# A change to a kernel

A Trainium2 kernel in Tile. Each change is traced through the code before it is run; then its result is given, and at the end why.

## The inputs

From the reference program:

~~~python
kernel_name = 'mk_gnn_preln_d1_gnn_r16_14283c'
_drawn_inputs = setup_inputs
def setup_inputs(seed: int=0):
    np.random.seed(seed)
    _w = jnp.asarray
    def _rec_inputs():
        import jax
        import jax.numpy as jnp
        _gk = jax.random.key(seed)
        x = -0.000202 + 1 * jax.random.normal(jax.random.fold_in(_gk, 1), (6250, 128), jnp.float32)
        src = jax.random.randint(jax.random.fold_in(_gk, 2), (200000,), 0, 6250, jnp.int32)
        dst = jnp.minimum((6250 * jax.random.uniform(jax.random.fold_in(_gk, 3), (200000,)) ** 2.0).astype(jnp.int32), 99999)
        _o = jnp.argsort(dst, stable=True)
        src = src[_o]
        dst = dst[_o]
        return (x, src, dst)
    x, src, dst = _rec_inputs()
    def _L0_gnn_setup():
        import jax, jax.numpy as jnp
        import numpy as np
        N = 3125
        E = 50000
        DIN = 128
        H = 256
        DOUT = 128
        NEG_SLOPE = 0.01
        def _lin(key, din, dout):
            return jax.random.normal(key, (din, dout), jnp.float32) * (1.0 / np.sqrt(din))
        def _sage_conv(x, src, dst, Wl, bl, Wr):
            agg = jax.ops.segment_max(x[src], dst, num_segments=x.shape[0])
            agg = jnp.where(jnp.isfinite(agg), agg, 0.0)
            return agg @ Wl + bl + x @ Wr
        key = jax.random.key(seed)
        ks = jax.random.split(key, 10)
        return {'x': jax.random.normal(ks[0], (N, DIN), jnp.float32), 'edge_index': jax.random.randint(ks[1], (2, E), 0, N, dtype=jnp.int64), 'Wl1': _lin(ks[2], DIN, H), 'bl1': jnp.zeros((H,), jnp.float32), 'Wr1': _lin(ks[3], DIN, H), 'Wl2': _lin(ks[4], H, H), 'bl2': jnp.zeros((H,), jnp.float32), 'Wr2': _lin(ks[5], H, H), 'Wl3': _lin(ks[6], H, DOUT), 'bl3': jnp.zeros((DOUT,), jnp.float32), 'Wr3': _lin(ks[7], H, DOUT)}
    _L0_gnn_all = _L0_gnn_setup()
    _L0_gnn_in = {k: v for k, v in _L0_gnn_all.items() if k in ('Wl1', 'bl1', 'Wr1', 'Wl2', 'bl2', 'Wr2', 'Wl3', 'bl3', 'Wr3')}
    del _L0_gnn_all
    return {'x': x, 'src': src, 'dst': dst, 'L0_gnn_Wl1': _L0_gnn_in['Wl1'], 'L0_gnn_bl1': _L0_gnn_in['bl1'], 'L0_gnn_Wr1': _L0_gnn_in['Wr1'], 'L0_gnn_Wl2': _L0_gnn_in['Wl2'], 'L0_gnn_bl2': _L0_gnn_in['bl2'], 'L0_gnn_Wr2': _L0_gnn_in['Wr2'], 'L0_gnn_Wl3': _L0_gnn_in['Wl3'], 'L0_gnn_bl3': _L0_gnn_in['bl3'], 'L0_gnn_Wr3': _L0_gnn_in['Wr3']}
def setup_inputs(seed=0):
    import zlib
    import numpy as np
    out = dict(_drawn_inputs(seed))
    spreads = {'L0_gnn_bl1': (0.0, 0.27), 'L0_gnn_bl2': (0.0, 0.1), 'L0_gnn_bl3': (0.0, 0.285)}
    factors = {}
    for name, (base, spread) in spreads.items():
        noise = np.random.default_rng([zlib.crc32(name.encode()), seed]).standard_normal(out[name].shape)
        drawn = base * np.exp(spread * noise) if base else spread * noise
        out[name] = jnp.asarray(drawn.astype(out[name].dtype))
    for name, factor in factors.items():
        out[name] = (out[name] * factor).astype(out[name].dtype)
    return out
~~~

## The kernel

This version passes the check below. Parts that the changes do not touch are left out, as marked.

~~~python
import itertools
from contextlib import ExitStack
import concourse.bass as bass
import concourse.tile as tile
from concourse import mybir
from concourse._compat import with_exitstack
from concourse.masks import make_identity
F32 = mybir.dt.float32
F32R = mybir.dt.float32r
BF16 = mybir.dt.bfloat16
I32 = mybir.dt.int32
I16 = mybir.dt.int16
U8 = mybir.dt.uint8
AF = mybir.ActivationFunctionType
OP = mybir.AluOpType
AX = mybir.AxisListType
P = 128
# ... lines 18 to 21 left out
T = 1573
# ... lines 23 to 26 left out
VT, NV = 3, 8
# ... lines 28 to 35 left out
NEAR, FIRST, HI = 20, 30, 11
LISTED = 0
NP = NEAR - LISTED
# ... lines 39 to 44 left out
EARLY = 44
@with_exitstack
def kernel_body(ctx: ExitStack, tc: tile.TileContext, x, src, dst,
                    Wl1, bl1, Wr1, Wl2, bl2, Wr2, Wl3, bl3, Wr3, out):
    nc = tc.nc
    N, D = x.shape
    (E,) = src.shape
    H = Wl1.shape[1]
    assert D == P and H == 2 * P and Wl3.shape[1] == D
    NT = -(-N // R)
    NG = NT // 2
    TAIL = N - (NT - 1) * R
    assert NT == 50 and 2 * P <= 256
    FULL = E // T
    REST = E - FULL * T
    assert FULL == P - 1 and 0 < REST and E + P <= P * T
    assert E % (WINS * WIN) == 0
# ... lines 62 to 65 left out
    assert NT * P <= NONE < LEAF and LEAF + NT * P < PAST < 1 << 15
    WIDE = list(range(VT, HI))
    NARROW = list(range(FIRST, NT)) + list(range(HI, FIRST))
    NW, NN = len(WIDE), len(NARROW)
    GROUPS = (
        [("n", i) for i in range(NP)],
        [("w", NW + v) for v in range(NV)],
        [("n", i) for i in range(NEAR, NN)],
        [("w", i) for i in range(NW)],
    )
    EXTRA = [("x", v) for v in range(NV)]
    PLANES = [units + (EXTRA if k == 1 else []) for k, units in enumerate(GROUPS)]
    NK, XK = len(GROUPS), len(GROUPS)
    LISTS = ([("n", i) for i in range(NEAR)],) + GROUPS[1:] + (EXTRA[XL:],)
    def tile_of(u):
        w, i = u
        return NARROW[i] if w == "n" else WIDE[i] if i < NW else None
    TILES = [[tile_of(u) for u in units] for units in LISTS]
    NL = len(LISTS)
    assert all(len(CAPS[k]) == len(LISTS[k]) and CAPS[k][0] <= FOLDS[k][0] <= FOLDS[k][1] < DEEP[k] for k in range(NL))
    dram = ctx.enter_context(tc.tile_pool(name="dram", bufs=1, space=bass.MemoryType.DRAM))
    const = ctx.enter_context(tc.tile_pool(name="const", bufs=1))
# ... lines 88 to 95 left out
    XB = 10
# ... lines 97 to 107 left out
    joined = {f: dram.tile([NV * P + 1, f], F32, name=f"joined{f}") for f in (D, H)}
# ... lines 109 to 115 left out
    assert TILES[0][-1] == NT - 1 and KEPT < P
# ... lines 117 to 135 left out
    first = setup.enter_context(tc.tile_pool(name="first", bufs=1))
    samples = first.tile([NS, WINS], I32, name="samples")
    nc.sync.dma_start(samples, dst.rearrange("(p k w) -> p k w", k=WINS, w=WIN)[:, :, 0])
    srci = first.tile([P, T], I32, tag="ends", name="srci")
    nc.vector.memset(srci[96:, REST:], 0)
    def lanes(q, t_sb, a, parts):
        for p0, p1 in parts:
            q.dma_start(t_sb[p0:p1, :], a[p0 * T : p1 * T].rearrange("(p t) -> p t", t=T))
    lanes(nc.scalar, srci, src, ((96, 112), (112, FULL)))
    nc.scalar.dma_start(srci[FULL:, :REST], src[FULL * T :].rearrange("(o t) -> o t", o=1))
    lanes(nc.sync, srci, src, ((0, 96),))
    iota_f = const.tile([P, P], F32, name="iota_f")
    nc.gpsimd.iota(iota_f, pattern=[[1, P]], base=0, channel_multiplier=0,
                   allow_small_or_imprecise_dtypes=True)
    part_f = const.tile([P, 1], F32, name="part_f")
    nc.gpsimd.iota(part_f, pattern=[[0, 1]], base=0, channel_multiplier=1,
                   allow_small_or_imprecise_dtypes=True)
    part_i = first.tile([P, 1], I32, name="part_i")
    nc.gpsimd.iota(part_i, pattern=[[0, 1]], base=0, channel_multiplier=1)
    windows = dst.rearrange("(a b) -> a b", b=WIN)
    idle = first.tile([P, WIN], I32, tag="win_d", name="idle", bufs=6)
    nc.gpsimd.indirect_dma_start(
        out=idle, out_offset=None, in_=windows, in_offset=bass.IndirectOffsetOnAxis(ap=part_i, axis=0)
    )
    node_f = first.tile([P, NT], F32, name="node_f")
    nc.gpsimd.iota(node_f, pattern=[[R, NT]], base=0, channel_multiplier=1,
                   allow_small_or_imprecise_dtypes=True)
    ident = const.tile([P, P], F32, name="ident")
# ... lines 164 to 171 stand in the diff
    nc.vector.memset(eps, EPS)
    floor = const.tile([1, H], F32, name="floor")
    nc.vector.memset(floor, -BIG)
    zeros = const.tile([1, H], F32, name="zeros")
    nc.vector.memset(zeros, 0.0)
    one = const.tile([P, 1], I32, name="one")
    nc.vector.memset(one, 1 << 7)
    hTb = [first.tile([P, XB, P], F32, tag=f"hTb{i}", name=f"hTb{i}") for i in range(2)]
    for t in hTb:
        nc.vector.memset(t[:, :, R:], 0.0)
    xs = [first.tile([P, XB, D], F32, tag=f"xs{i}", name=f"xs{i}") for i in range(NT // XB)]
    nc.vector.memset(xs[-1][:, XB - 1, :], 0.0)
    before = const.tile([P, P], F32, name="before")
    nc.vector.tensor_scalar(before, iota_f, part_f, None, op0=OP.is_gt)
    def load_x(b):
        a0, b1 = b * XB, min((b + 1) * XB, NT - 1)
        if b1 < (b + 1) * XB:
            nc.sync.dma_start(xs[b][:TAIL, XB - 1, :], x[(NT - 1) * R :, :])
        v = x[a0 * R : b1 * R, :].rearrange("(a b) d -> b a d", b=R)
        for p0, p1 in ((0, 96), (96, 112), (112, R)):
            nc.sync.dma_start(xs[b][p0:p1, : b1 - a0, :], v[p0:p1, :, :])
    BLOCKS = list(range(NT // XB - 1, -1, -1))
    for b in BLOCKS:
        load_x(b)
    s_t = first.tile([NS, WINS], I32, name="s_t")
# ... lines 197 to 203 left out
    nc.vector.tensor_tensor(
        is_r, iota_f[:NS, None, :].to_broadcast([NS, WINS, P]), s_r[:, :, None].to_broadcast([NS, WINS, P]), op=OP.is_equal
    )
    is_c = first.tile([NS, WINS, NT], BF16, name="is_c")
    nc.vector.tensor_tensor(
        is_c, iota_f[:NS, None, :NT].to_broadcast([NS, WINS, NT]), s_c[:, :, None].to_broadcast([NS, WINS, NT]), op=OP.is_equal
# ... lines 210 to 225 left out
    win_i = first.tile([P, NT], I32, name="win_i")
    nc.vector.tensor_copy(win_i, win_f)
    nc.vector.tensor_scalar(node_f, node_f, -0.5, None, op0=OP.add)
    c_i = first.tile([P, T], I32, tag="c_i", name="c_i")
# ... lines 230 to 233 left out
    nc.vector.tensor_scalar(c_i, srci, float((NT - 1) * R), float(LEAF), op0=OP.is_ge, op1=OP.mult)
# ... lines 235 to 237 left out
    dsti = first.tile([P, T], I32, tag="ends", name="dsti")
# ... lines 239 to 241 left out
    used = const.tile([P, 1], F32, name="used")
    nc.vector.tensor_scalar(used, part_f, float(R), None, op0=OP.is_lt)
    slope = const.tile([P, 1], F32, name="slope")
    nc.vector.tensor_scalar(slope, used, SLOPE, None, op0=OP.mult)
    cap = const.tile([P, 1], F32, name="cap")
    nc.vector.tensor_scalar(cap, used, 2.0, -1.0, op0=OP.mult, op1=OP.add)
    nc.vector.tensor_scalar(cap, cap, BIG, None, op0=OP.mult)
    low = const.tile([P, 1], F32, name="low")
# ... lines 250 to 254 left out
    def ln_stats(b):
        st = first.tile([P, XB, 6], F32, tag="st", name="st", bufs=2)
        mv[b] = first.tile([P, XB, 2], F32, tag="mv", name="mv", bufs=2)
        for i in range(XB):
            nc.vector.bn_stats(st[:R, i, :], xs[b][:R, i, :])
# ... lines 260 to 270 left out
    def ln_rows(b):
        ln_factors(b)
        for i in range(XB):
            nc.vector.tensor_scalar(
                hs[b % 2][:R, i, :], xs[b][:R, i, :], rstd[b][:R, i : i + 1], nm[b][:R, i : i + 1],
# ... lines 276 to 285 left out
    def ln_rows_relu(b):
        for i in range(XB):
            nc.scalar.activation(
                hs[b % 2][:R, i, :], xs[b][:R, i, :], AF.Relu, bias=nm[b][:R, i : i + 1], scale=rstd[b][:R, i : i + 1]
# ... lines 290 to 307 left out
    at_i = edge.tile([P, NT], I32, name="at_i")
    count_n = edge.tile([P, NT], F32, name="count_n")
    next_m = first.tile([P, P], F32, name="next_m")
    nc.vector.tensor_scalar(next_m, iota_f, part_f, -1.0, op0=OP.subtract, op1=OP.is_equal)
    sums_w = first.tile([P, NT], F32, name="sums_w")
    def window(c):
        win_d = first.tile([P, WIN], I32, tag="win_d", name="win_d", bufs=6)
# ... lines 315 to 331 left out
    rows_n = edge.tile([P, NN, WINDOW[1]], I16, name="rows_n")
    rows_w = edge.tile([P, NW + NV, 2 * CUT], I16, name="rows_w")
    rows_x = edge.tile([P, NV, CUT], I16, name="rows_x")
    pos_i = edge.tile([P, NV], I32, name="pos_i")
    rem = edge.tile([P, NV], F32, name="rem")
    def row(u):
        w, i = u
        if w == "n":
            n = WINDOW[i >= NEAR]
            o, at = rows_n[:, i, :n], at_i[:, NARROW[i] : NARROW[i] + 1]
        elif i < NW:
            o, at = rows_w[:, i, :], at_i[:, WIDE[i] : WIDE[i] + 1]
        else:
            o, at = rows_w[:, i, :CUT], pos_i[:, i - NW : i - NW + 1]
        nc.gpsimd.indirect_dma_start(
            out=o, out_offset=None, in_=singly, in_offset=bass.IndirectOffsetOnAxis(ap=at, axis=0)
        )
    over = keep.tile([P, 9], F32, name="over")
    bad = keep.tile([P, 2], F32, name="bad")
    def sorted_check():
        shift = first.tile([P, P], F32, name="shift")
        nc.vector.tensor_scalar(shift, iota_f, part_f, 1.0, op0=OP.subtract, op1=OP.is_equal)
        ends_n = first.tile([P, 2], F32, name="ends_n")
        nc.vector.tensor_scalar(ends_n[:, 0:1], dsti[:, T - 1 :], 1.0, None, op0=OP.add)
        nc.vector.tensor_scalar(ends_n[:, 1:2], dsti[:, 0:1], 1.0, None, op0=OP.add)
        last_p = psum.tile([P, 1], F32, tag="t", bufs=2, name="last_p")
        nc.tensor.matmul(last_p, shift, ends_n[:, 0:1], start=True, stop=True)
        falls = first.tile([P, T], F32, tag="c_i", name="falls")
        nc.vector.tensor_tensor(falls[:, 1:], dsti[:, 1:], dsti[:, : T - 1], op=OP.is_lt)
        nc.vector.reduce_sum(bad[:, 1:2], falls[:, 1:], axis=AX.X)
# ... lines 362 to 400 stand in the diff
        nc.vector.tensor_copy(ab[:, :, 2], each)
# ... lines 402 to 411 stand in the diff
                nc.tensor.matmul(
# ... lines 413 to 431 stand in the diff
        nc.vector.tensor_tensor(rem, of_p[:, :, 1], by_row, op=OP.subtract)
        nc.vector.tensor_tensor(rem, of_p[:, :, 2], rem, op=OP.min)
        nc.vector.tensor_scalar(
# ... lines 435 to 445 stand in the diff
        k = w.shape[0] // P
        t = pool.tile([P, k, w.shape[1]], F32, name=name)
        nc.sync.dma_start(t, w.rearrange("(k p) f -> p k f", p=P))
        return t
    def load_b(b, name, pool):
        t = pool.tile([1, b.shape[0]], F32, name=name)
        nc.sync.dma_start(t, b.rearrange("(o f) -> o f", o=1))
        return t
    wr, wl, bias, bias3 = [], [], [], []
    def load_layer(i, keep_in, pool):
        wr.append(load_w((Wr1, Wr2, Wr3)[i], f"wr{i + 1}", keep_in))
        wl.append(load_w((Wl1, Wl2, Wl3)[i], f"wl{i + 1}", keep_in))
    def split_bias(i, keep_in, pool):
        b = bias[i]
        FO = b.shape[1]
        rest = pool.tile([1, H], F32, tag="rest", name="rest")
        b3 = pool.tile([1, 3, H], BF16, tag="b_parts", name="b_parts", bufs=3)
        nc.vector.tensor_copy(b3[:, 0, :FO], b)
        nc.vector.tensor_sub(rest[:, :FO], b, b3[:, 0, :FO])
        nc.vector.tensor_copy(b3[:, 1, :FO], rest[:, :FO])
        nc.vector.tensor_sub(b3[:, 2, :FO], rest[:, :FO], b3[:, 1, :FO])
        t = keep_in.tile([3, FO], BF16, name=f"bias3_{i}")
        for k in range(3):
            nc.sync.dma_start(t[k : k + 1, :], b3[:, k, :FO])
        bias3.append(t)
    HALF = FIRST + NP // 2
    ORDER = list(range(FIRST, HALF)) + list(range(VT)) + list(range(HALF, NT)) + list(range(VT, FIRST))[::-1]
    offd = const.tile([P, P], F32, name="offd")
    ident_b = const.tile([P, P], BF16, name="ident_b")
    upto = const.tile([P, P], F32, name="upto")
    def more_consts():
        nc.vector.tensor_sub(offd, ones, ident)
        nc.vector.tensor_copy(ident_b, ident)
        nc.vector.tensor_scalar(upto, iota_f, part_f, None, op0=OP.is_ge)
    more_consts()
    turn_w = iter(ORDER)
    def some(n):
        for c in itertools.islice(turn_w, n):
# ... lines 484 to 488 left out
    for d in (32, 64, 96):
        moved[d] = const.tile([P, P], F32, name=f"moved{d}")
    end_i = [keep.tile([P, len(LISTS[k])], I32, name=f"end_i{k}") for k in range(NL)]
    picked = [edge.tile([P, len(LISTS[k]), DEEP[k]], I16, name=f"picked{k}") for k in range(NL)]
    to_i = [edge.tile([P, len(LISTS[k])], I32, name=f"to_i{k}") for k in range(NL)]
# ... lines 494 to 496 left out
    down = [const.tile([P, DEEP[k] + 1], F32, name=f"down{k}") for k in range(NL)]
    lim = [const.tile([P, DEEP[k]], F32, name=f"lim{k}") for k in range(NL)]
    def list_consts():
        for d in (32, 64, 96):
            nc.vector.tensor_scalar(moved[d], iota_f, part_f, float(d), op0=OP.subtract, op1=OP.is_equal)
        for k in range(NL):
# ... lines 503 to 509 left out
            for n, g in itertools.groupby(range(m), key=lambda i: most[i]):
# ... lines 511 to 514 left out
    def rows_of(us):
        w, i = us[0]
        assert [u for u in us] == [(w, i + j) for j in range(len(us))]
        return {"n": rows_n, "w": rows_w, "x": rows_x}[w][:, i : i + len(us), :]
    def count_of(us):
        w, i = us[0]
        if w == "w" and i >= NW:
            return rem[:, i - NW : i - NW + len(us)]
        c = (NARROW if w == "n" else WIDE)[i]
        return count_n[:, c : c + len(us)]
    def width_of(us):
        w, i = us[0]
        ns = {WINDOW[j >= NEAR] if w == "n" else 2 * CUT if w == "w" and j < NW else CUT for w, j in us}
# ... lines 528 to 536 left out
    def mask_rows(us, S):
# ... lines 538 to 540 left out
        nc.vector.tensor_tensor(
            past, iota_f[:, None, :W].to_broadcast([P, n, W]), count_of(us)[:, :, None].to_broadcast([P, n, W]),
            op=OP.is_ge,
        )
        nc.vector.scalar_tensor_tensor(r[:, :, :W], past, float(PAST), r[:, :, :W], op0=OP.mult, op1=OP.max)
    def flag_rows(us, S):
# ... lines 547 to 549 left out
        J = CUT if wide else CB if us[0][1] >= NEAR else CN
        b = S(3, I32, n, J)
        if wide:
            ri, g, o, seen = (S(i, I32, n, J) for i in (0, 1, 2, 1))
# ... lines 554 to 562 left out
        else:
            g, seen = (S(i, I32, n, J) for i in (1, 1))
# ... lines 565 to 570 left out
        if wide and us[0][1] >= NW:
            c, seen = S(1, I32, n, J), S(2, I32, n, J)
# ... lines 573 to 576 left out
            x = rows_of([("x", i - NW) for _, i in us])
            nc.vector.tensor_scalar(f, b, 0.0, float(PAST), op0=OP.is_equal, op1=OP.mult)
# ... lines 579 to 584 left out
        if W > J:
            nc.vector.tensor_scalar(f[:, :, J:], r[:, :, J:W], float(NONE), float(LEAF), op0=OP.is_lt, op1=OP.mult)
            nc.vector.tensor_tensor(r[:, :, J:W], r[:, :, J:W], f[:, :, J:], op=OP.add)
    def pick_rows(k, i0, us, S):
        n, W, most = len(us), width_of(us), DEEP[k]
        w, u = us[0]
        m = min(most, LESS[max(q for q in LESS if q[0] == w and q[1] <= u)]) if w == "n" or w == "w" and u < NW else most
        base = float(0 if w == "x" else LEAF)
        whole = S(0, F32, n, W)
        nc.vector.scalar_tensor_tensor(
            whole, rows_of(us)[:, :, :W], float(PAST), rows_of(us)[:, :, :W], op0=OP.is_lt, op1=OP.mult
# ... lines 596 to 607 left out
        nc.vector.tensor_scalar(there, top, max(base, 1.0), None, op0=OP.is_ge)
        left = left_n[k][:, i0 : i0 + n]
        nc.vector.reduce_sum(left, there, axis=AX.X)
        if m < most:
            nc.vector.memset(picked[k][:, i0 : i0 + n, m:], 0)
            full = S(0, F32, n, 1)[:, :, 0]
            nc.vector.tensor_scalar(full, left, float(m), float(most - m), op0=OP.is_ge, op1=OP.mult)
            nc.vector.tensor_add(left, left, full)
    def rank_rows(k, S, pool):
        n, V = len(LISTS[k]), DEEP[k] + 1
        eq, run = S(0, F32, V, n), S(2, F32, V, n)
        nc.vector.tensor_tensor(
            eq, down[k][:, :, None].to_broadcast([P, V, n]), left_n[k][:, None, :].to_broadcast([P, V, n]), op=OP.is_equal
# ... lines 621 to 637 left out
        at_r = pool.tile([P, len(LISTS[0])], I32, tag="rank_i", name="rank_i")
        nc.vector.tensor_scalar(at_r[:, :n], at[:, :n], -1.0, None, op0=OP.add)
        lo = pool.tile([P, len(LISTS[0])], I32, tag="rank_lo", name="rank_lo")
# ... lines 641 to 645 left out
        has = pool.tile([P, len(LISTS[0])], F32, tag="rank_h", name="rank_h")
        nc.vector.tensor_scalar(has[:, :n], left_n[k], 0.0, None, op0=OP.is_gt)
        nc.vector.scalar_tensor_tensor(at[:, :n], to_i[k], -float(n * P), has[:, :n], op0=OP.add, op1=OP.mult)
        i = 0
        while i < n:
            w, j = LISTS[k][i]
            us = [(w, j)]
            while i + len(us) < n and LISTS[k][i + len(us)] == (w, j + len(us)) and not (w == "w" and j + len(us) == NW):
                us.append((w, j + len(us)))
            if w != "x" and not (w == "w" and j >= NW):
                nc.vector.tensor_scalar(has[:, : len(us)], count_of(us), 0.0, None, op0=OP.is_le)
                nc.vector.tensor_add(at[:, i : i + len(us)], at[:, i : i + len(us)], has[:, : len(us)])
# ... lines 658 to 667 left out
    def place(k, us, S, at):
# ... lines 669 to 671 left out
        nc.vector.tensor_tensor(
            hot, iota_f[:, None, :].to_broadcast([P, n, P]), lane_f[:, of, None].to_broadcast([P, n, P]), op=OP.is_equal
        )
        for q, (o, m) in enumerate(RAGGED[k]):
            nc.vector.scalar_tensor_tensor(
                data[:, :, o : o + m], block_f[:, of, None].to_broadcast([P, n, m]), float(q), picked[k][:, of, :m],
                op0=OP.is_equal, op1=OP.mult,
# ... lines 679 to 702 left out
    def window_check():
        for i, (c0, c1, n) in enumerate(
            ((FIRST, NT, WINDOW[0]), (HI, FIRST, WINDOW[1]), (VT, HI, 2 * CUT))
        ):
            t = made.tile([P, NT], F32, name="past_window")
            nc.vector.tensor_scalar(t[:, : c1 - c0], count_n[:, c0:c1], float(n), None, op0=OP.is_gt)
            nc.vector.reduce_sum(over[:, 5 + i : 6 + i], t[:, : c1 - c0], axis=AX.X)
# ... lines 710 to 725 left out
    def lookups(us, least, s, pool, tags=("v", "v8")):
# ... lines 727 to 729 left out
        nc.vector.scalar_tensor_tensor(v, least, float(P if wide else 2 * P), least, op0=OP.is_lt, op1=OP.mult)
# ... lines 731 to 734 left out
        while i < n:
            k = next(k for k, units in enumerate(PLANES) if us[i] in units)
# ... lines 737 to 749 left out
    assert NG % BATCH == 0
# ... lines 751 to 773 left out
    ln_root(3)
    some(6)
    ln_rows(4)
    places(FIRST, HALF)
    for i in range(half):
        row(("n", i))
    places(0, VT)
    some(5)
    ln_relu(4)
    ln_rows(3)
    ln_stats(2)
    some(5)
    ln_turn(4)
    ln_root(2)
    ln_halves(4)
    ln_relu(3)
    ln_rows(2)
    ln_stats(1)
    ln_root(1)
    mask_rows(L0[:half], S_first)
    flag_rows(L0[:half], S_first)
    places(HALF, NT)
    for i in range(half, NEAR):
        row(("n", i))
    some(6)
# ... lines 799 to 804 stand in the diff
    ln_stats(0)
    ln_root(0)
    some(6)
    ln_turn(2)
    ln_rows_relu(1)
    ln_halves(2)
    ln_factors(0)
    some(6)
    ln_turn(1)
    ln_rows_relu(0)
    mask_rows(L0[half:NP], S_first)
    flag_rows(L0[half:NP], S_first)
    ln_halves(1)
    pick_rows(0, half, L0[half:NP], S_first)
    some(NT)
    ln_turn(0)
    least = first.tile([P, NP, NG], I16, name="least_a")
    for g0 in range(0, NG, BATCH):
        expand(L0[:half], CN, g0, 0, least[:, :half, :], S_first)
    for g0 in range(0, NG, BATCH):
        expand(L0[half:NP], CN, g0, 0, least[:, half:, :], S_first)
# ... lines 826 to 832 stand in the diff
        split_bias(i, const, first)
    for layer in range(3):
        nc.sync.dma_start(tables[layer][0:1, :], floor[:, : widths[layer]])
    for (f, k), s in best.items():
        n = len(LISTS[k]) * P
        nc.sync.dma_start(s[n : n + 1, :], floor[:, :f])
# ... lines 839 to 848 stand in the diff
        hT_p = psum.tile([P, K, P], F32, tag="t", bufs=2, name="hT_p")
        for k in range(K):
            nc.tensor.transpose(hT_p[:, k, :], h[:, k * P : (k + 1) * P], ident)
        hT = hTs[a % len(hTs)]
        nc.scalar.copy(hT[:, :K, :R], hT_p[:, :, :R])
        later_on(1, lambda: nc.sync.dma_start(across[layer][a, :, :], hT[:, :K, :].rearrange("p k f -> p (k f)")))
        if a == NT - 1:
            return None
        pr = node.tile([P, 2, H], F32R, tag="pr", name="pr", bufs=3)
        nc.scalar.copy(pr[:, 0, :F], h[:, :F])
        return pr
    def keep_halves(layer, a, h, pr):
        if pr is None:
            return
        F = widths[layer]
        nc.vector.tensor_sub(pr[:, 1, :F], h[:, :F], pr[:, 0, :F].bitcast(F32))
        later_on(1, lambda: nc.sync.dma_start(pairs[layer][a // 2][:, a % 2, :, :], pr[:, :, :F].bitcast(F32)))
    h_ts = [node.tile([P, H], F32, name=f"h{i}") for i in range(4)]
    turn_h = [0]
    for h in h_ts:
        nc.vector.memset(h, -BIG)
    hTs = [node.tile([P, 2, P], F32, name=f"hT{i}") for i in range(3)]
    for hT in hTs:
        nc.vector.memset(hT[:, :, R:], 0.0)
    RING = 8
    def sides(g):
        return 1 if g == NG - 1 else 2
    def chunks(layer, k):
        n = 8 if widths[layer] == P else 4
        units = PLANES[k]
        for w in "wnx":
            us = [i for i, u in enumerate(planes(layer, k)) if u[0] == w]
            for i0 in range(0, len(us), n):
                part = us[i0 : i0 + n]
                yield part[0] - (NV if w == "x" else 0), width(k, part), part[0], units[part[0]][1] if w == "w" else None
    pair_q, idx_q = {}, {}
    def load_idx(layer, k, g):
        w = (2 if k else 1) * FW[k] if layer else IW[k]
        assert stored[k] == IW[k]
# ... lines 888 to 914 left out
    def parts_of(layer, k):
        for w in "wnx":
            us = [i for i, u in enumerate(planes(layer, k)) if u[0] == w]
            for i0 in range(0, len(us), HOT // P):
                yield us[i0], width(k, us[i0 : i0 + HOT // P])
# ... lines 920 to 927 left out
    def one_hot(layer, k, g, c, w, s):
# ... lines 929 to 941 left out
        if k and s and layer == 0:
            nc.vector.tensor_scalar(hot[:, :w], d, beyond, None, op0=OP.is_equal)
# ... lines 944 to 961 left out
    def products(step, s, p):
# ... lines 963 to 966 left out
        c0, pw = next(q for q in parts_of(layer, k) if q[0] <= c < q[0] + q[1] // P)
# ... lines 968 to 993 left out
    class Listed:
# ... lines 995 to 1008 left out
        def release(self, t):
            of, key, at, _ = self.group(*self.seq[t])
            if at:
                return
            assert here_now[0] >= listed_at[self.k]
            self.lets[key] = let = ring.tile([P, 4], I32, tag="let", name="let", bufs=14)
            nc.scalar.activation(let[:, : of.shape[1]], of, AF.Identity, scale=1.0)
# ... lines 1016 to 1020 left out
        def gather(self, t):
            q, j = self.seq[t]
            b, i = self.block(q, j)
            if i == 0:
                self.tiles[q, b, j < 0] = ring.tile([P, self.B, self.F], F32, tag="g", name="g", bufs=RING)
            _, key, at, final = self.group(q, j)
            let = self.lets.pop(key) if at == self.n - 1 or final else self.lets[key]
            got = nc.gpsimd.indirect_dma_start(
                out=self.tiles[q, b, j < 0][:, i, :], out_offset=None, in_=tables[self.layer],
                in_offset=bass.IndirectOffsetOnAxis(ap=let[:, at : at + 1], axis=0),
            )
            behind = 1 if self.layer else 4
            if len(maxed) >= behind:
                tc.add_manual_dep(got.ins, maxed[-behind].ins.name, SYNC, reason="gathers keep to the steps")
# ... lines 1035 to 1142 left out
    class Joined:
# ... lines 1144 to 1170 left out
        def scan(self, i):
            a = self.acc[:, i, : NV * P]
# ... lines 1173 to 1205 left out
    def plan(t, rank, f):
        agenda.setdefault((t, rank), []).append(f)
    LET, FRESH, TURN, MAXIMA, REST, LINEAR, MERGE, SOONER, GATHER, FETCH = range(10)
    LEAD = 2
    accs = {}
    def S_acc(i, dt, a, b):
        return view(acc_t[i // 2][:, 1, i % 2 * 12 * P :], dt, a, b)
# ... lines 1213 to 1218 left out
    def move(k, t):
        for us in parts_of_list(k, 12 * P):
            got = []
            plan(t, MAXIMA, lambda us=us, got=got: got.extend(place(k, us, S_acc, (1, 3))))
            plan(t + 1, MAXIMA, lambda us=us, got=got: gather_rows(k, us, *got))
            t += 2
        plan(t, MAXIMA, lambda: known(k))
        return t
    def late_rows(k):
        us = LISTS[k]
        i0 = 0
        for part in [list(p) for _, p in itertools.groupby(us, key=lambda u: u[0])]:
# ... lines 1231 to 1236 left out
    def rank(k):
        chores.append((8, lambda: rank_rows(k, S_acc, made)))
        sends_at[len(chores) - 1] = k
    def late_lookups(us, s):
        got = {}
        for g0 in range(0, NG, BATCH):
            def part(g0=g0):
                if g0 == 0:
                    got[0] = made.tile([P, len(us), NG], I16, tag="least", name="least", bufs=2)
                expand(us, CB if us[0][0] == "n" else CUT, g0, s, got[0], S_acc)
            chores.append(((.27 if us[0][0] == "n" else .43) * len(us), part))
        chores.append((2, lambda: lookups(us, got[0], s, made)))
    parts_at = [0]
    def end_part():
        parts_at.append(len(chores))
    late_rows(1)
    late_lookups(LISTS[1], 0)
    late_lookups(LISTS[1], 1)
    late_rows(2)
    late_lookups(EXTRA, 0)
    end_part()
    cuts = -(-len(LISTS[2]) // 8)
    for i in range(cuts):
        late_lookups(LISTS[2][len(LISTS[2]) * i // cuts : len(LISTS[2]) * (i + 1) // cuts], 0)
    late_rows(3)
    end_part()
    for s in range(2):
        late_lookups(LISTS[3], s)
    chores.append((6, lambda: pick_rows(XK, 0, LISTS[XK], S_acc)))
    rank(XK)
    end_part()
    chore_us = {}
    def spread(n0, n1, t0, t1):
        total, done = sum(c for c, _ in chores[n0:n1]), 0.0
        for n in range(n0, n1):
            c, f = chores[n]
            t = t0 + int((t1 - t0) * done / total)
            plan(t, MAXIMA, f)
            chore_us[t] = chore_us.get(t, 0.0) + c
            done += c
            if n in sends_at:
# ... lines 1278 to 1284 stand in the diff
        end = begins[layer + 1]
        for k in (0, 2, 3):
            every = 1 if layer == 0 or k == 3 or ends_at[layer, k] == end else 2
            for j in range(len(TILES[k])):
                t = ends_at[layer, k] + 4 + every * j
                node_n[t] = node_n.get(t, 0) + 1
    def step_us(t):
        layer, k, g, (_, w, _, odd_u) = steps[t]
        nodes = node_n.get(t, 0)
        if layer == 0:
            one = w / 1024
            on_v = 1.3 * one * (1 + (odd_u is not None)) + (0.8 * one if k else 0.0) + 0.6
            on_a = (2.3 if k else 4.7) * one + 0.3
            return max(on_a, on_v + chore_us.get(t, 0.0)) + 1.2 * nodes
        one, both = w / 512, sides(g) == 2
        on_v = 1.25 * one * (1 + (both and odd_u is not None)) + 0.45 + 1.6 * nodes
        return max((1.87 if both else 0.94) * one + 2.4 * nodes, on_v)
    clock = [0.0]
    for t in range(len(steps)):
        clock.append(clock[-1] + step_us(t))
    def room(t):
        us = clock[t + 1] - clock[t]
        return max(us - 1.25 * node_n.get(t, 0), 0.3 * us)
    def step_at(us):
        return max(t for t in range(begins[1]) if clock[t] <= max(us, 0.0))
    DELAY = (8, 6, 6)
    POOL_US, LAND_US, BEHIND_US = 1.26, 12.0, 75.0
    SOON = 4
    rows_at = 1
    early_list = Listed(0, 0)
    for layer in range(3):
        b0, end = begins[layer], begins[layer + 1]
        lists_ = [early_list if (layer, k) == (0, 0) else Listed(layer, k) if layer or k < NK else None for k in range(NL)]
        early = 0 if layer else EARLY
        turn = ends_at[layer, 2] - DELAY[layer]
        whens = []
        t0, t1 = max(b0 + 2, rows_at), end - 1 - SOON
# ... lines 1322 to 1324 left out
        if alone:
            own = [(3, t) for t in range(len(lists_[3].seq))]
            later_n = len(items) * sum(map(room, range(turn, t1))) / sum(map(room, range(t0, t1)))
            heads = [t for t, (q, j) in enumerate(lists_[3].seq) if j == 0 and q]
            cut = min(heads, key=lambda t: abs(len(own) - t - later_n))
            mid = next(i for i, (k, _) in enumerate(items) if k == 2)
            items = items[:mid] + own[:cut] + [q for q in items if q[0] == 2] + own[cut:]
            parted = len(items) - (len(own) - cut)
        for part, t0, t1 in (((items[:parted], t0, turn), (items[parted:], turn, t1)) if alone else ((items, t0, t1),)):
            total = [0.0]
            for t in range(t0, t1):
                total.append(total[-1] + room(t))
# ... lines 1337 to 1339 left out
            for i in range(n):
                while total[t + 1] <= total[-1] * i / n:
                    t += 1
                whens.append(t0 + t)
        done_at, at, now = [0] * NL, 0, BEHIND_US
        for i, (k, t) in enumerate(items):
            li = lists_[k]
            if layer == 0:
                if whens[i] is None:
                    over_at = 24 + 1.25 * i
                else:
                    now = max(now, clock[loaded_in[k] + 3] if k in loaded_in else now)
                    whens[i] = min(step_at(now), t1)
                    now = over_at = now + POOL_US
                at = max(at, min(step_at(over_at + LAND_US) + 1, t1 + SOON))
            if whens[i] is not None:
                plan(max(whens[i] - LEAD, 0), LET, lambda li=li, t=t: li.release(t))
                plan(whens[i], GATHER, lambda li=li, t=t: li.gather(t))
                if layer:
                    at = max(at, whens[i] + (SOON if k == NK - 1 and not (alone and i < parted) else DELAY[layer]))
            plan(at, MAXIMA, lambda li=li, t=t: li.maximum(t))
# ... lines 1361 to 1368 left out
        def stages(ta, key, make, after=(3, 4, 5, 6)):
            plan(ta, FETCH, begin(key, make))
# ... lines 1371 to 1373 left out
            ):
                plan(ta + d, rank, lambda stage=stage: getattr(accs[key], stage)())
        for k in range(NK):
            t0 = max(ends_at[layer, k], done_at[k] + gap, done_at[XK] + gap if k == 1 else 0) + 1
            if k == 1:
# ... lines 1379 to 1381 left out
                plan(t0, LET, start)
                for v in range(NV):
                    plan(t0 + 2 * v, FETCH, lambda key=key, v=v: accs[key].fetch(v))
                    plan(t0 + 3 + 2 * v, MAXIMA, lambda key=key, v=v: accs[key].join(v))
                    plan(t0 + 4 + 2 * v, MERGE, lambda key=key, v=v: accs[key].merge(v))
                for i in range(widths[layer] // P):
                    plan(t0 + 19 + i, MERGE, lambda key=key, i=i: accs[key].scan(i))
                for v in range(NV):
                    plan(t0 + 21 + 2 * v, TURN, lambda key=key, v=v: accs[key].send(v))
                nodes = [
                    ((layer, None, a), lambda layer=layer, a=a: Node(layer, None, a, None)) for a in range(VT)
                ]
                t0 += 39
# ... lines 1395 to 1399 left out
            t0 = max(t0, late + 1)
            last = layer == 2 and k == NK - 1
            every = 1 if last or layer == 0 or k in (1, 3) or ends_at[layer, k] == end else 2
            for j, (key, make) in enumerate(nodes):
                stages(t0 + every * j, key, make, (2, 3, 3, 4) if last else (2, 3, 4, 5) if k == NK - 1 else (3, 4, 5, 6))
            late = t0 + every * (len(nodes) - 1)
# ... lines 1406 to 1423 left out
    def load_until(i):
# ... lines 1425 to 1427 left out
        while loaded[0] < len(order):
            used = [sum(x) for x in zip(*(tiles(j) for j in range(i, loaded[0] + 1)))]
# ... lines 1430 to 1437 left out
            if sum(1 + (order[j][0] > 0) for j in range(i, paired[0] + 1)) > PAIRS:
                return
            load_pair(*order[paired[0]])
            paired[0] += 1
    def make_hots(t, most):
        while jobs_h and most and jobs_h[0][0] <= t + LOOK and hot_free(t):
            most -= 1
            _, i, job = jobs_h.pop(0)
            load_until(i)
            one_hot(*job)
    LOOK = 6
    setup.close()
    work = main.enter_context(tc.tile_pool(name="work", bufs=1))
    making = ExitStack()
    made = making.enter_context(tc.tile_pool(name="made", bufs=1, side="right"))
    acc_t = [work.tile([P, 2, n * P], F32, name=f"acc{i}") for i, n in enumerate((NP + len(GROUPS[3]), NV + len(GROUPS[2])))]
    ACC = ((0, 0), (1, 0), (1, NV), (0, NP))
    def cut_off(i):
        nc.vector.memset(acc_t[0][:, i, (NP - 1) * P + KEPT : NP * P], -BIG)
    cut_off(0)
    pair_until(0)
    load_until(0)
    halves_of = list(zip(parts_of_list(0, 12 * P), ((1, 3), (0, 2)), strict=True))
    rank_rows(0, S_acc, made)
    placed = [place(0, us, S_acc, at) for us, at in halves_of]
# ... lines 1463 to 1477 stand in the diff
        here = None
        here_now[0] = t
        if t == begins[1]:
            making.close()
            cut_off(1)
            fields.close()
            later = ctx.enter_context(tc.tile_pool(name="later", bufs=1, side="right"))
            open_later.append(later)
            for i in (1, 2):
                load_layer(i, later, later)
        if t < len(steps):
            st = steps[t]
            layer, k, g, _ = st
            if (layer, k) not in accs:
                i, o = ACC[k]
                accs[layer, k] = acc_t[i][:, : widths[layer] // P, o * P : (o + len(GROUPS[k])) * P]
            here = (st,)
        def act(*ranks):
            for r in ranks:
                for f in agenda.get((t, r), ()):
                    f()
        put_off_until(t)
        act(LET, FETCH, FRESH, TURN)
        make_hots(t, 1 if t else HOTS)
# ... lines 1502 to 1509 left out
        act(MAXIMA, REST, LINEAR, MERGE, SOONER, GATHER)
# ... lines 1511 to 1524 left out
    falls_s = const.tile([P, 1], F32, name="falls_s")
    nc.vector.reduce_sum(falls_s, falls_p, axis=AX.X)
    nc.vector.tensor_scalar(falls_s, falls_s, 1.0, None, op0=OP.min)
    falls_i = const.tile([P, 1], I32, name="falls_i")
# ... lines 1529 to 1531 left out
    with tc.If(general > 0):
        general_path(tc, psum, dram, const, x, src, dst, wl, wr, (bl1, bl2, bl3), ones, ident, iota_f, part_f, upto, out)
def general_path(tc, psum, dram, const, x, src, dst, wl, wr, biases, ones, ident, iota_f, part_f, upto, out):
    nc = tc.nc
    N, D = x.shape
    (E,) = src.shape
    H = wl[0].shape[2]
    NA = -(-N // P)
    FULL = E // T
    REST = E - FULL * T
    with tc.tile_pool(name="all", bufs=1) as edges, tc.tile_pool(name="each", bufs=2) as work:
# ... lines 1543 to 1546 left out
        srci = edges.tile([P, T], I32, name="g_srci")
        dsti = edges.tile([P, T], I32, name="g_dsti")
# ... lines 1549 to 1553 left out
        ab_i = edges.tile([P, T], I32, name="g_ab_i")
        ab = {k: edges.tile([P, T], F32, name=f"g_dst_{k}") for k in "ab"}
        def split():
            nc.vector.tensor_copy(dstf, dsti)
            for k, op, by in (("a", OP.arith_shift_right, 7), ("b", OP.bitwise_and, P - 1)):
                nc.vector.tensor_scalar(ab_i, dsti, by, None, op0=op)
                nc.vector.tensor_copy(ab[k], ab_i)
        split()
        below = edges.tile([P, P], F32, name="g_below")
        nc.vector.tensor_scalar(below, iota_f, part_f, None, op0=OP.is_lt)
# ... lines 1564 to 1577 left out
        def one_hots(t):
            c = work.tile([P, 2], F32, name="g_ab_t")
            nc.vector.tensor_copy(c[:, 0:1], ab["a"][:, bass.ds(t, 1)])
            nc.vector.tensor_copy(c[:, 1:2], ab["b"][:, bass.ds(t, 1)])
            oa = work.tile([P, NA], F32, name="g_oa_t")
            nc.vector.tensor_scalar(oa, iota_f[:, :NA], c[:, 0:1], None, op0=OP.is_equal)
            ob = work.tile([P, P], F32, name="g_ob_t")
            nc.vector.tensor_scalar(ob, iota_f, c[:, 1:2], None, op0=OP.is_equal)
            return oa, ob
        def count(oa, ob):
            p = psum.tile([P, NA], F32, tag="t", bufs=2, name="g_count")
            nc.tensor.matmul(p, ob, oa, start=True, stop=True)
            nc.vector.tensor_add(nxt, nxt, p)
        with tc.For_i(0, T, 1) as t:
            count(*one_hots(t))
# ... lines 1593 to 1596 left out
        sorted_ = dram.tile([P * T, 2], I32, name="g_sorted")
        with tc.For_i(0, T, 1) as t:
            oa, ob = one_hots(t)
            pair = work.tile([P, 2], I32, name="g_pair")
# ... lines 1601 to 1617 left out
            nc.vector.scalar_tensor_tensor(s2, dT, d, below, op0=OP.is_equal, op1=OP.mult)
            nc.vector.reduce_sum(at[:, 1:2], s2, axis=AX.X)
            pos = work.tile([P, 1], I32, name="g_pos")
# ... lines 1621 to 1625 left out
            count(oa, ob)
        back = edges.tile([P, T, 2], I32, name="g_back")
# ... lines 1628 to 1634 left out
        mask = ab["a"]
        nc.vector.memset(mask[:, 0:1], -BIG)
        nc.vector.tensor_tensor(mask[:, 1:], dstf[:, 1:], dstf[:, : T - 1], op=OP.is_equal)
        as_mask(mask[:, 1:], mask[:, 1:])
        tmp = ab["b"]
        nc.vector.tensor_scalar(tmp, dstf, dstf[:, 0:1], None, op0=OP.is_equal)
# ... lines 1641 to 1644 left out
        fix_i = edges.tile([P, 1], I32, name="g_fix_i")
        nc.vector.tensor_add(fix_i, fix_f, run)
        ends = edges.tile([P, 2, P], F32, name="g_ends")
        for j, t in enumerate((0, T - 1)):
            p = psum.tile([P, P], F32, tag="t", bufs=2, name="g_ends_p")
            nc.tensor.transpose(p, dstf[:, t : t + 1].to_broadcast([P, P]), ident)
            nc.vector.tensor_copy(ends[:, j, :], p)
        goes_on = edges.tile([P, P], F32, name="g_goes_on")
        nc.vector.memset(goes_on[:, 0:1], 0.0)
        nc.vector.tensor_tensor(goes_on[:, 1:], ends[:, 0, 1:], ends[:, 1, : P - 1], op=OP.is_equal)
        through = edges.tile([P, P], F32, name="g_through")
        nc.vector.tensor_tensor(through, ends[:, 0, :], ends[:, 1, :], op=OP.is_equal)
# ... lines 1657 to 1659 left out
        has = edges.tile([P, NA], F32, name="g_has")
        nc.vector.tensor_scalar(has, hist, 0.0, None, op0=OP.is_gt)
        end_i = edges.tile([P, NA], I32, name="g_end_i")
# ... lines 1663 to 1687 left out
        for layer in range(3):
# ... lines 1689 to 1692 left out
            with tc.For_i(0, T, 1) as t:
                i = work.tile([P, 1], I32, name="g_i")
# ... lines 1695 to 1724 left out
            for a in range(NA):
# ... lines 1726 to 1730 left out
                nc.vector.tensor_scalar(agg[:, :F], agg[:, :F], has[:, a : a + 1], None, op0=OP.mult)
# ... lines 1732 to 1784 left out
~~~

## The check

Each version is built for the chip and then run in the instruction-level simulator with its race detector on. The run must end, and the outputs must be finite and agree with the reference within bounds. A version can fail by a data race, a semaphore race, a deadlock, NaN or inf, wrong values, a read of memory that it has not written, or a refusal by the build. The simulator fills memory that was never written with NaN and refuses most reads of bytes that still belong to an earlier tile. Tile gives a tile its slot at its first write; tiles of one tag take their slots in the order in which the code first writes them, while other ready work may be reordered; a deadlock over slots is found when the kernel is built. The race detector takes semaphore waits and drains, with what follows from them, as order. Queue order serves between TensorE's matmuls and transposes, except in the row-tile case below; on another engine it does not order a compute instruction's write after an earlier compute instruction's read, whatever the distance. It also counts as data races, when nothing orders them, two engines on one PSUM bank and 32-partition quadrant, reads included; two matmuls from different row tiles of one tiling mode into one bank and quadrant; and two Pool instructions in which different Q7 cores both read or both write the same 16 partitions, the cores being counted from each operand's start partition. A wait on an engine's compute instruction covers its earlier compute instructions. Most reads of SBUF or PSUM bytes last written under another tensor's name are refused, padding included.

## Change 1, to the kernel above

~~~diff
--- before.py
+++ after.py
@@ -164,8 +164,6 @@
     make_identity(nc, ident)
     ones = const.tile([P, P], F32, name="ones")
     nc.vector.memset(ones, 1.0)
-    ones_h = first.tile([P, P], BF16, name="ones_h")
-    nc.vector.memset(ones_h, 1.0)
     ones_b = const.tile([3, P], BF16, name="ones_b")
     nc.vector.memset(ones_b, 1.0)
     eps = const.tile([P, 1], F32, name="eps")
@@ -362,39 +360,46 @@
         nc.vector.tensor_tensor(bad[:, 0:1], ends_n[:, 1:2], last_p, op=OP.is_lt)
     last_i = keep.tile([P, VT], I32, name="last_i")
     mask_v = keep.tile([P, NV * P], BF16, name="mask_v")
-    def virtual():
-        nrow_i = first.tile([P, VT], I32, name="nrow_i")
+    def virtual(room):
+        free = itertools.count(NV * P, 16)
+        def small(n, dt):
+            o = next(free)
+            assert o + 16 <= 11 * P + 64
+            return room(0)[:, o : o + n] if dt == F32 else room(0)[:, o : o + n].bitcast(dt)
+        ones_h = room(0)[:, 11 * P + 64 : 12 * P].bitcast(BF16)
+        nc.vector.memset(ones_h, 1.0)
+        nrow_i = small(VT, I32)
         nc.vector.tensor_scalar(nrow_i, count_n[:, :VT], float(CUT - 1), None, op0=OP.add)
         nc.vector.tensor_scalar(nrow_i, nrow_i, CUT.bit_length() - 1, None, op0=OP.arith_shift_right)
-        nrow = first.tile([P, VT], F32, name="nrow")
+        nrow = small(VT, F32)
         nc.vector.tensor_copy(nrow, nrow_i)
-        pre = first.tile([P, VT], F32, name="pre")
+        pre = small(VT, F32)
         nc.vector.memset(pre, 0.0)
         for c in range(1, VT):
             nc.vector.tensor_add(pre[:, c : c + 1], pre[:, c - 1 : c], nrow[:, c - 1 : c])
         v_p = psum.tile([P, VT], F32, tag="t", bufs=2, name="v_p")
         nc.tensor.matmul(v_p, before, nrow, start=True, stop=False)
         nc.tensor.matmul(v_p, ones, pre, start=False, stop=True)
-        iota_r = first.tile([P, NV * P], F32, tag="xs0", name="iota_r")
+        iota_r = room(0)[:, : NV * P]
         for v in range(NV):
             nc.vector.tensor_scalar(iota_r[:, v * P : (v + 1) * P], iota_f, float(v * P), None, op0=OP.add)
-        vs = first.tile([P, VT], F32, name="vs")
+        vs = small(VT, F32)
         nc.vector.tensor_copy(vs, v_p)
-        ve = first.tile([P, VT], F32, name="ve")
+        ve = small(VT, F32)
         nc.vector.tensor_add(ve, vs, nrow)
-        has = first.tile([P, VT], F32, name="has_v")
+        has = small(VT, F32)
         nc.vector.tensor_scalar(has, nrow, 1.0, None, op0=OP.max)
-        each = first.tile([P, VT], F32, name="each")
+        each = small(VT, F32)
         nc.vector.reciprocal(each, has)
         nc.vector.scalar_tensor_tensor(each, each, 1.0, count_n[:, :VT], op0=OP.mult, op1=OP.mult)
         nc.vector.tensor_copy(nrow_i, each)
         nc.vector.tensor_copy(each, nrow_i)
-        short = first.tile([P, VT], F32, name="short")
+        short = small(VT, F32)
         nc.vector.tensor_mul(short, each, nrow)
         nc.vector.tensor_tensor(short, short, count_n[:, :VT], op=OP.is_lt)
         nc.vector.tensor_add(each, each, short)
         nc.vector.tensor_scalar(each, each, float(CUT), None, op0=OP.min)
-        ab = first.tile([P, VT, 3], F32, name="ab")
+        ab = small(VT * 3, F32).rearrange("p (a b) -> p a b", b=3)
         nc.vector.tensor_mul(ab[:, :, 2], vs, each)
         nc.vector.tensor_sub(ab[:, :, 0], at_n[:, :VT], ab[:, :, 2])
         nc.vector.tensor_add(ab[:, :, 1], count_n[:, :VT], ab[:, :, 2])
@@ -402,10 +407,9 @@
         of_p = psum.tile([P, NV, 3], F32, tag="t", bufs=2, name="of_p")
         sels = []
         for c in range(VT):
-            under = first.tile([P, NV * P], F32, tag="xs1", name="under")
-            nc.vector.tensor_scalar(under, iota_r, ve[:, c : c + 1], None, op0=OP.is_lt)
-            sel = first.tile([P, NV * P], F32, tag=f"xs{2 + c}", name="sel")
-            nc.vector.scalar_tensor_tensor(sel, iota_r, vs[:, c : c + 1], under, op0=OP.is_ge, op1=OP.mult)
+            sel = room(1 + c)[:, : NV * P]
+            nc.vector.tensor_scalar(sel, iota_r, ve[:, c : c + 1], None, op0=OP.is_lt)
+            nc.vector.scalar_tensor_tensor(sel, iota_r, vs[:, c : c + 1], sel, op0=OP.is_ge, op1=OP.mult)
             sels.append(sel)
         for v in range(NV):
             for c in range(VT):
@@ -413,19 +417,18 @@
                     of_p[:, v, :], sels[c][:, v * P : (v + 1) * P], ab[:, c, :], start=(c == 0), stop=(c == VT - 1)
                 )
         nc.vector.tensor_scalar(has, nrow, 1.0, None, op0=OP.min)
-        starts = first.tile([P, VT, NV * P], BF16, tag="ends", name="starts")
+        starts = [room(1 + c)[:, NV * P :].bitcast(BF16) for c in range(VT)]
         for c in range(VT):
             nc.vector.tensor_scalar(
-                starts[:, c, :], iota_r, vs[:, c : c + 1], has[:, c : c + 1], op0=OP.is_equal, op1=OP.mult
+                starts[c], iota_r, vs[:, c : c + 1], has[:, c : c + 1], op0=OP.is_equal, op1=OP.mult
             )
         st_p = psum.tile([P, 2, 512], F32, tag="pg", name="st_p", bufs=3)
         for h in range(2):
             for c in range(VT):
                 nc.tensor.matmul(
-                    st_p[:, h, :], ones_h, starts[:, c, h * 512 : (h + 1) * 512], start=(c == 0), stop=(c == VT - 1)
+                    st_p[:, h, :], ones_h, starts[c][:, h * 512 : (h + 1) * 512], start=(c == 0), stop=(c == VT - 1)
                 )
-        yield
-        by_row = first.tile([P, NV], F32, name="by_row")
+        by_row = small(NV, F32)
         nc.vector.tensor_scalar(by_row, iota_f[:, :NV], float(P), part_f, op0=OP.mult, op1=OP.add)
         nc.vector.tensor_tensor(by_row, of_p[:, :, 2], by_row, op=OP.mult)
         nc.vector.tensor_tensor(pos_i, of_p[:, :, 0], by_row, op=OP.add)
@@ -435,11 +438,11 @@
             mask_v, st_p.rearrange("p h c -> p (h c)"), -2.0, 1.0, op0=OP.mult, op1=OP.add
         )
         nc.vector.tensor_scalar(mask_v, mask_v, BIG, None, op0=OP.mult)
-        last = first.tile([P, VT], F32, name="last")
+        last = small(VT, F32)
         nc.vector.scalar_tensor_tensor(last, ve, -float(NV * P + 1), has, op0=OP.add, op1=OP.mult)
         nc.vector.tensor_scalar(last, last, 0.0, float(NV * P), op0=OP.min, op1=OP.add)
         nc.vector.tensor_copy(last_i, last)
-        outside = first.tile([P, VT], F32, name="outside")
+        outside = small(VT, F32)
         nc.vector.tensor_scalar(outside, ve, float(NV * P), None, op0=OP.is_gt)
         nc.vector.reduce_sum(over[:, 4:5], outside, axis=AX.X)
     def load_w(w, name, pool):
@@ -799,6 +802,7 @@
     ln_turn(3)
     ln_halves(3)
     pick_rows(0, 0, L0[:half], S_first)
+    sorted_check()
     some(4)
     ln_relu(2)
     ln_factors(1)
@@ -826,7 +830,7 @@
     ln_halves(0)
     lookups(L0[:NP], least, 0, first, ("hs0", "hs1"))
     places(VT, FIRST)
-    for i in range(NEAR, NN):
+    for i in range(NEAR, NN - 6):
         row(("n", i))
     load_layer(0, const, first)
     for i in range(3):
@@ -839,10 +843,6 @@
         nc.sync.dma_start(s[n + 1 :, :], zeros[:, :f])
     for f, s in joined.items():
         nc.sync.dma_start(s[NV * P :, :], zeros[:, :f])
-    sorted_check()
-    rows_v = virtual()
-    next(rows_v)
-    next(rows_v, None)
     def halves(layer, a, h):
         F = widths[layer]
         K = F // P
@@ -1278,7 +1278,7 @@
                 k = sends_at[n]
                 loaded_in[k] = move(k, t + 1)
     loaded_in = {}
-    for (n0, n1), (t0, t1) in zip(itertools.pairwise(parts_at), ((5, 54), (55, 108), (110, 172))):
+    for (n0, n1), (t0, t1) in zip(itertools.pairwise(parts_at), ((7, 54), (55, 108), (110, 172))):
         spread(n0, n1, t0, t1)
     node_n = {}
     for layer in range(3):
@@ -1463,15 +1463,17 @@
     for (us, _), got in zip(halves_of, placed):
         gather_rows(0, us, *got)
     fold_rows(0)
-    for t in range(EARLY):
-        early_list.release(t)
-        early_list.gather(t)
-        if t == 5:
-            for v in range(NV):
-                row(("w", NW + v))
-    for i in range(NW):
-        row(("w", i))
-    window_check()
+    def early_gathers(t0, t1):
+        for t in range(t0, t1):
+            early_list.release(t)
+            early_list.gather(t)
+    early_gathers(0, 12)
+    plan(1, MAXIMA, lambda: virtual(lambda i: acc_t[i // 2][:, 1, i % 2 * 12 * P : (i % 2 + 1) * 12 * P]))
+    plan(2, MAXIMA, window_check)
+    plan(2, GATHER, lambda: [row(("w", NW + v)) for v in range(NV)])
+    plan(2, GATHER, lambda: early_gathers(12, EARLY))
+    plan(4, GATHER, lambda: [row(("n", i)) for i in range(NN - 6, NN)])
+    plan(8, GATHER, lambda: [row(("w", i)) for i in range(NW)])
     before_ = None
     open_later = []
     for t in range(max(max(agenda)[0] + 1, len(steps) + 1)):
~~~

### Trace

1. Hunks in order.
 - `ones_h` leaves pool `first`.
 - `virtual` becomes a plain function with a `room` argument. Its scratch moves from `first` (tags `xs0`.., `ends`) to views of `acc_t[.][:, 1, :]`. PSUM tags stay `t` and `pg`.
 - `sel` is built in place, and `starts` is a list of three bf16 views.
 - `by_row`, `last` and `outside` move to `small`.
 - `sorted_check()` moves up, to just after the first `pick_rows(0, 0, ...)`.
 - The last 6 narrow rows leave the pre-loop gathers.
 - The old `virtual` calls go.
 - The first chore range starts at 7 instead of 5.
 - Early gathers split 12 + 32. `virtual`, `window_check` and the row gathers go on the agenda at steps 1, 2, 4 and 8.

2. Room geometry. NW = 11 - 3 = 8 and NN = 20 + 19 = 39. So `acc_t[0]` is [128, 2, 28*128] and `acc_t[1]` is [128, 2, 27*128]. `room(i)` takes 1536 floats of plane 1: 0..1535 or 1536..3071, inside 3584 and 3456. With VT = 3 the rooms used are 0 to 3, all disjoint.

3. Does `small` overrun? It starts at 1024 in steps of 16, and the assert allows an end up to 1472, which is 28 pieces. The calls are nrow_i, nrow, pre, vs, ve, has, each, short, ab, by_row, last and outside: 12, with the last start at 1200. The widest piece is `ab` with 9 floats, then `by_row` with 8. Both are under 16.

4. `ones_h` is room 0 at 1472..1535: 64 floats, 128 bf16, so [128, 128], the old shape. `starts[c]` is 512 floats, or 1024 bf16, beside `sel` at 0..1023. The slices `h * 512 : (h + 1) * 512` fit, and `iota_r` matches 1024. No two of these views overlap.

5. In-place `sel`: `tensor_scalar(sel, iota_r, ve...)`, then `scalar_tensor_tensor(sel, iota_r, vs, sel)`. Input and output are the same elements at the same addresses, so there is no shifted overlap. The Trainium skill's Vector page says consecutive Vector operations need a wait for read-after-write; these accesses are to tracked tiles in the normal scheduling path, so the wait is generated. All Vector inputs start at partition 0.

6. Is each scratch byte written before it is read? `pre` is memset, then its columns 1 and 2 are added. `nrow`, `vs`, `ve`, `has` and `each` are each written whole. `ab[:, :, 0]`, `[1]` and `[2]` are all written before the matmuls. `rem`, `pos_i` and `last_i` keep their own tiles. All room bytes belong to the names `acc0` and `acc1`, so no foreign tensor name arises.

7. Does anyone else hold plane 1 at step 1? `place` and `gather_rows` for list 0 use `S_acc`, the same bytes, but are emitted before the loop, with `fold_rows(0)` after them. Later `S_acc` users are chores from step 7 and `move`, after a chore. The layer 0 accumulator is `[:, : widths[layer] // P]`; width 128 gives plane 0 only. Plane 1 is entered at `cut_off(1)` at `begins[1]`. So no printed user's live data is overwritten, and the write-after-read waits come from tile tracking.

8. Is anything from `first` read after `setup.close()`? `virtual` reads `count_n` (edge), `iota_f`, `part_f`, `before` and `ones` (const), `pos_i` and `rem` (edge), and `over`, `last_i` and `mask_v` (keep). It also reads `at_n`, whose declaration is left out. If it lay in `first`, the read would be a late use of a closed pool. The printed neighbours `at_i` and `count_n` are in `edge`, but this remains unseen.

9. Moved `sorted_check`. It reads `dsti`, still the holder of tag `ends` since the old call came later. `falls` takes tag `c_i`, one slot. A problem would arise only if `S_first` holds a tile of that tag across this point, because `S_first` is used again after it. The definition of `S_first` is left out, so no failure follows from the print. `bad` is in `keep`. `last_p` has a short life on tag `t`.

10. PSUM. `st_p` is [128, 2, 512] fp32, two banks; three slots make six banks, and `t` adds two. Inside the loop `st_p` shares `pg` with step products. Tag `pg` has three slots, so `st_p` can take one beside theirs and no cycle forms. On tag `t`, `v_p` is copied to `vs` before `of_p` needs anything from it, and no further `t` tile is opened before `of_p`'s last reads. The `of_p` groups open and close one after another: `start=(c == 0)`, `stop=(c == VT - 1)` per v. Each group ends before the next clears the bits, so finished data stays, as the PSUM page says only bits are cleared.

11. Row gathers against consumers. Virtual rows are gathered at step 2 GATHER, after `pos_i` at step 1 MAXIMA; `late_rows(1)` starts at step 7. Narrow rows 33..38 come at step 4, before `late_rows(2)`, which follows list 1's chores. Wide rows come at step 8; `late_rows(3)` lies in the second range, 55 and up. At the old start of 5 these orders would also hold; at 7 there is margin. Every index 20..38 is still issued: 20..32 early, 33..38 at step 4.

12. Are gathers 12..43 emitted before their maxima? Maximum i is placed at `step_at(24 + 1.25 * i + 12) + 1`. For i = 12 that is 51 us. Full chunks of plane 0 cost about 5.0 us each (4.7 + 0.3), the shorter last chunk about 2.2, an average near 4.1. So 51 us falls near step 12, far past 2. Even i = 0, at 36 us, falls near step 8. Gather 43 is emitted at step 2 while its maximum is later still. Non-early releases start from 75 us, near step 17, less `LEAD` 2, so the sequence of `let` and `g` tiles keeps its order: 0..11, 12..43, then 44 onward.

13. `gather` adds a manual edge only to an existing `maxed[-4]`, an earlier instruction, so no backward edge arises. The `release` assert on `here_now` sees 2 at the new place, not less than before.

14. `window_check` at step 2 uses `made`, open until `begins[1]`, and writes `over` columns 5..7. `virtual` writes column 4. `mask_v` is consumed by `Joined` and `last_i` by `Node`, far later. Space falls in `first` and does not grow elsewhere.

15. Weighing. No printed line gives a fault. The riskiest new access is the scratch in plane 1 of `acc_t`, closed by `acc_t[i][:, : widths[layer] // P, ...]` for layer 0 and by chores starting at 7. Two unseen declarations, `at_n` and `S_first`, keep some risk of a deadlock. The forecast is a pass.

Verdict before the run: it passes the check (chance of passing: 75 in 100).

### Result

The version passed the check. It also gave the right result on a Trainium2 chip.

## Why change 1 passed

A near version was refused by the build:

~~~text
ValueError: Not enough space for pool "made" with 4.21875 kb per partition, max_allocated=0 in MemoryType.SB. There was 3.8125 kb per partition left
  Pool allocated at kernel.py:1447
  line 1778, in kernel: kernel_body(tc, *args)
~~~

From that version to this one:

~~~diff
--- before.py
+++ after.py
@@ -165,6 +165,4 @@
     ones = const.tile([P, P], F32, name="ones")
     nc.vector.memset(ones, 1.0)
-    ones_h = const.tile([P, P], BF16, name="ones_h")
-    nc.vector.memset(ones_h, 1.0)
     ones_b = const.tile([3, P], BF16, name="ones_b")
     nc.vector.memset(ones_b, 1.0)
@@ -363,11 +361,18 @@
     last_i = keep.tile([P, VT], I32, name="last_i")
     mask_v = keep.tile([P, NV * P], BF16, name="mask_v")
-    def virtual(pool, room):
-        nrow_i = pool.tile([P, VT], I32, name="nrow_i")
+    def virtual(room):
+        free = itertools.count(NV * P, 16)
+        def small(n, dt):
+            o = next(free)
+            assert o + 16 <= 11 * P + 64
+            return room(0)[:, o : o + n] if dt == F32 else room(0)[:, o : o + n].bitcast(dt)
+        ones_h = room(0)[:, 11 * P + 64 : 12 * P].bitcast(BF16)
+        nc.vector.memset(ones_h, 1.0)
+        nrow_i = small(VT, I32)
         nc.vector.tensor_scalar(nrow_i, count_n[:, :VT], float(CUT - 1), None, op0=OP.add)
         nc.vector.tensor_scalar(nrow_i, nrow_i, CUT.bit_length() - 1, None, op0=OP.arith_shift_right)
-        nrow = pool.tile([P, VT], F32, name="nrow")
+        nrow = small(VT, F32)
         nc.vector.tensor_copy(nrow, nrow_i)
-        pre = pool.tile([P, VT], F32, name="pre")
+        pre = small(VT, F32)
         nc.vector.memset(pre, 0.0)
         for c in range(1, VT):
@@ -379,21 +384,21 @@
         for v in range(NV):
             nc.vector.tensor_scalar(iota_r[:, v * P : (v + 1) * P], iota_f, float(v * P), None, op0=OP.add)
-        vs = pool.tile([P, VT], F32, name="vs")
+        vs = small(VT, F32)
         nc.vector.tensor_copy(vs, v_p)
-        ve = pool.tile([P, VT], F32, name="ve")
+        ve = small(VT, F32)
         nc.vector.tensor_add(ve, vs, nrow)
-        has = pool.tile([P, VT], F32, name="has_v")
+        has = small(VT, F32)
         nc.vector.tensor_scalar(has, nrow, 1.0, None, op0=OP.max)
-        each = pool.tile([P, VT], F32, name="each")
+        each = small(VT, F32)
         nc.vector.reciprocal(each, has)
         nc.vector.scalar_tensor_tensor(each, each, 1.0, count_n[:, :VT], op0=OP.mult, op1=OP.mult)
         nc.vector.tensor_copy(nrow_i, each)
         nc.vector.tensor_copy(each, nrow_i)
-        short = pool.tile([P, VT], F32, name="short")
+        short = small(VT, F32)
         nc.vector.tensor_mul(short, each, nrow)
         nc.vector.tensor_tensor(short, short, count_n[:, :VT], op=OP.is_lt)
         nc.vector.tensor_add(each, each, short)
         nc.vector.tensor_scalar(each, each, float(CUT), None, op0=OP.min)
-        ab = pool.tile([P, VT, 3], F32, name="ab")
+        ab = small(VT * 3, F32).rearrange("p (a b) -> p a b", b=3)
         nc.vector.tensor_mul(ab[:, :, 2], vs, each)
         nc.vector.tensor_sub(ab[:, :, 0], at_n[:, :VT], ab[:, :, 2])
@@ -424,5 +429,5 @@
                     st_p[:, h, :], ones_h, starts[c][:, h * 512 : (h + 1) * 512], start=(c == 0), stop=(c == VT - 1)
                 )
-        by_row = pool.tile([P, NV], F32, name="by_row")
+        by_row = small(NV, F32)
         nc.vector.tensor_scalar(by_row, iota_f[:, :NV], float(P), part_f, op0=OP.mult, op1=OP.add)
         nc.vector.tensor_tensor(by_row, of_p[:, :, 2], by_row, op=OP.mult)
@@ -434,9 +439,9 @@
         )
         nc.vector.tensor_scalar(mask_v, mask_v, BIG, None, op0=OP.mult)
-        last = pool.tile([P, VT], F32, name="last")
+        last = small(VT, F32)
         nc.vector.scalar_tensor_tensor(last, ve, -float(NV * P + 1), has, op0=OP.add, op1=OP.mult)
         nc.vector.tensor_scalar(last, last, 0.0, float(NV * P), op0=OP.min, op1=OP.add)
         nc.vector.tensor_copy(last_i, last)
-        outside = pool.tile([P, VT], F32, name="outside")
+        outside = small(VT, F32)
         nc.vector.tensor_scalar(outside, ve, float(NV * P), None, op0=OP.is_gt)
         nc.vector.reduce_sum(over[:, 4:5], outside, axis=AX.X)
@@ -1464,5 +1469,5 @@
             early_list.gather(t)
     early_gathers(0, 12)
-    plan(1, MAXIMA, lambda: virtual(made, lambda i: acc_t[i // 2][:, 1, i % 2 * 12 * P : (i % 2 + 1) * 12 * P]))
+    plan(1, MAXIMA, lambda: virtual(lambda i: acc_t[i // 2][:, 1, i % 2 * 12 * P : (i % 2 + 1) * 12 * P]))
     plan(2, MAXIMA, window_check)
     plan(2, GATHER, lambda: [row(("w", NW + v)) for v in range(NV)])
~~~

The narrowest place shown is pool `made`. In the near version `virtual(pool, room)` was called with `made`, so it opened twelve small tiles there. Padded to 32 bytes per partition (Tile's rule for SBUF), ten tiles of 12 bytes take 320, `ab` (36 bytes) takes 64 and `by_row` takes 32: 416 bytes.

The message asks for 4.21875 KiB = 4320 bytes, with 3.8125 KiB = 3904 left. The shortfall is 416 bytes, exactly those twelve tiles. Moving `ones_h` out of `const` alone would free 256 bytes and leave 160 lacking; that variant is not run.

This version allocates none of them. `small` hands out 16-float pieces of `room(0)` from 1024, and the last piece ends at 1216, below the 1472 where `ones_h` starts. `sel` and `starts` share rooms 1 to 3 without overlap.

The borrowed bytes are idle: layer 0 accumulates in plane 0 when its width is 128, the list 0 uses of `S_acc` are issued before the loop, and chores start at step 7. The rule is space, stated by the message; the byte tally comes from the code. Simulator and chip results were both reported good.

The trace in hindsight. The forecast was right. Steps 2 to 4 and 7 decided it: the scratch pieces are disjoint and plane 1 is idle at step 1. The tight pool was closed only by step 14's clause that space "does not grow elsewhere", with no sum for `made`; the near run shows how little room was left. Step 12's average of 4.1 us leaves out `chore_us`, which enters from step 7, so its later step numbers are estimates. Step 11 checked the order of issue but not that narrow rows 33 to 38 queue on Pool behind all 44 early gathers; the pass settles that. Steps 8 and 9 rested on the unprinted `at_n` and `S_first`, and step 10 on unprinted users of tag `pg`; the pass settles these for this schedule.

To carry over. When scratch moves out of a pool that has closed, total the padded bytes in the pool that receives it; if it borrows a live tile instead, check that the pieces are disjoint and that their plane is idle at that step.
